# A change to a kernel

A Trainium2 kernel in raw Bass. Each change is traced through the code before it is run; then its result is given, and at the end why.

## The inputs

From the reference program:

~~~python
kernel_name = 'mk_prb_d1_jaxref_r4_c3cc49'
_drawn_inputs = setup_inputs
def setup_inputs(seed: int=0):
    np.random.seed(seed)
    _w = jnp.asarray
    def _L0_attn_setup():
        import jax, jax.numpy as jnp
        import numpy as np
        N_HEAD = 16
        N_EMBED = 512
        N_BLOCK = 512
        THETA = 10000.0
        def _rope_cos_sin(n_head, head_dim):
            freqs = THETA ** (-(jnp.arange(0, head_dim, 2, dtype=jnp.float32) / head_dim))
            t = jnp.arange(n_head, dtype=jnp.float32)
            ang = jnp.outer(t, freqs)
            return (jnp.cos(ang)[None, :, None, :], jnp.sin(ang)[None, :, None, :])
        def _apply_rope(x, cos, sin):
            B, H, T, hd = x.shape
            xp = x.reshape(B, H, T, hd // 2, 2)
            a, b = (xp[..., 0], xp[..., 1])
            out = jnp.stack([a * cos - b * sin, a * sin + b * cos], axis=-1)
            return out.reshape(B, H, T, hd)
        key = jax.random.key(seed)
        ks = jax.random.split(key, 5)
        E = N_EMBED
        x = jax.random.normal(ks[0], (2, 512, E), dtype=jnp.float32)
        s = 1.0 / np.sqrt(E)
        w_attn = jax.random.normal(ks[1], (E, 3 * E), dtype=jnp.float32) * s
        b_attn = jnp.zeros((3 * E,), dtype=jnp.float32)
        w_proj = jax.random.normal(ks[2], (E, E), dtype=jnp.float32) * s
        b_proj = jnp.zeros((E,), dtype=jnp.float32)
        return {'x': x, 'w_attn': w_attn, 'b_attn': b_attn, 'w_proj': w_proj, 'b_proj': b_proj}
    _L0_attn_in = _L0_attn_setup()
    def _L0_ffn_setup():
        import jax, jax.numpy as jnp
        import numpy as np
        TOP_K = 2
        key = jax.random.key(seed)
        k1, k2, k3, k4 = jax.random.split(key, 4)
        B, S, H, I, E = (2, 256, 512, 352, 8)
        hidden_states = jax.random.normal(k1, (B, S, H), dtype=jnp.float32)
        gate_w = jax.random.normal(k2, (E, H), dtype=jnp.float32) * (1.0 / np.sqrt(H))
        w1 = jax.random.normal(k3, (E, 2 * I, H), dtype=jnp.float32) * (1.0 / np.sqrt(H))
        w2 = jax.random.normal(k4, (E, H, I), dtype=jnp.float32) * (1.0 / np.sqrt(I))
        return {'hidden_states': hidden_states, 'gate_w': gate_w, 'w1': w1, 'w2': w2}
    _L0_ffn_in = _L0_ffn_setup()
    _d = {'L0_attn_x': _L0_attn_in['x'], 'L0_attn_w_attn': _L0_attn_in['w_attn'], 'L0_attn_b_attn': _L0_attn_in['b_attn'], 'L0_attn_w_proj': _L0_attn_in['w_proj'], 'L0_attn_b_proj': _L0_attn_in['b_proj'], 'L0_ffn_gate_w': _L0_ffn_in['gate_w'], 'L0_ffn_w1': _L0_ffn_in['w1'], 'L0_ffn_w2': _L0_ffn_in['w2']}
    _x0 = _d['L0_attn_x']
    _d['L0_attn_x'] = jax.random.normal(jax.random.fold_in(jax.random.key(seed), 1), (2, 1024, 512), dtype=_x0.dtype)
    del _x0
    return _d
def setup_inputs(seed=0):
    import zlib
    import numpy as np
    out = dict(_drawn_inputs(seed))
    spreads = {'L0_attn_b_attn': (0.0, 0.8), 'L0_attn_b_proj': (0.0, 0.1)}
    factors = {}
    for name, (base, spread) in spreads.items():
        noise = np.random.default_rng([zlib.crc32(name.encode()), seed]).standard_normal(out[name].shape)
        drawn = base * np.exp(spread * noise) if base else spread * noise
        out[name] = jnp.asarray(drawn.astype(out[name].dtype))
    for name, factor in factors.items():
        out[name] = (out[name] * factor).astype(out[name].dtype)
    return out
~~~

## The kernel

This version passes the check below. Parts that the changes do not touch are left out, as marked.

~~~python
import concourse.bass as bass
from concourse import mybir
import itertools
from contextlib import ExitStack
F32 = mybir.dt.float32
F32R = mybir.dt.float32r
BF16 = mybir.dt.bfloat16
U32 = mybir.dt.uint32
I32 = mybir.dt.int32
ALU = mybir.AluOpType
ACT = mybir.ActivationFunctionType
AX = mybir.AxisListType
P = 128
B, S, D = 2, 1024, 512
T = B * S
H, HD = 16, 32
DK = D // P
CH = 512
NCH = T // CH
TPC = CH // P
NT = T // P
E, I, TOPK = 8, 352, 2
HG = P // HD
NG = H // HG
# ... lines 25 to 28 left out
SLOT_TILES = T * TOPK // P + E - 1
XW = D + 2
PAIR = 2
# ... lines 32 to 34 left out
EARLY = S // P
I_TILES = [(0, 128), (128, 128), (256, 96)]
def as_f32(ap):
    return ap.bitcast(F32)
# ... lines 39 to 47 left out
def project_qkv(nc, keep, scratch, x, w_attn, bias_qk, bias_qk_pair, bias_v, gate_t, rope_cos, rope_sin,
                rope_cos_col, rope_sin_col):
    ctx = ExitStack()
    with ctx:
# ... lines 52 to 57 left out
        turned = [keep["o_t"][:, i, :].rearrange("p (k n) -> p k n", n=D) for i in range(2)]
# ... lines 59 to 99 left out
        RING = 6
# ... lines 101 to 144 left out
        def _(sp):
# ... lines 146 to 152 left out
            def load_w(i):
                lo, hi = parts[i]
                sp.dma_start(w_raw[:, :, lo:hi], w_view[:, :, lo:hi]).then_inc(w_in[i], 16)
# ... lines 156 to 164 left out
            with sp.Fori(0, NCH) as c:
                sp.wait_ge(xn_done, (c + 1) * TPC)
                sp.dma_start(x_raw[:, bass.ds(c * TPC, TPC), 0:D], xn[:]).then_inc(xn_stored, 16)
                sp.wait_ge(v_ones, 1)
                for a in range(TPC):
                    sp.wait_ge(v_ready, c * TPC + (a + 1))
                    sp.dma_start(v_view[:, bass.ds(c * TPC + a, 1), :], st_v[:, a:a + 1].rearrange("p a i h d -> p a (i h d)")).then_inc(v_free[a], 16)
                for i in range(QK_TILES):
                    sp.wait_ge(st_ready, c * QK_TILES + (i + 1 + QK_TILES))
                    sp.dma_start(qk_hi_view[i, :, bass.ds(c * CH, CH)], as_f32(st_hi[:, i % STG, :])).then_inc(st_free[i % STG], 16)
                    sp.dma_start(qk_lo_view[i, :, bass.ds(c * CH, CH)], as_f32(st_lo[:, i % STG, :])).then_inc(st_free[i % STG], 16)
# ... lines 176 to 217 left out
        def _(act):
            act.dma_start(cos_row[:], rope_cos.partition_broadcast(P)).then_inc(rope_in, 16)
            act.dma_start(sin_row[:], rope_sin.partition_broadcast(P)).then_inc(rope_in, 16)
            act.dma_start(gate_raw[:], gate_t.rearrange("(k p) e -> p k e", p=P)).then_inc(gate_in, 16)
            act.dma_start(bias_v_row[:], bias_v.partition_broadcast(P)).then_inc(small_in, 16)
# ... lines 223 to 237 left out
            def qk_high(i):
                lo, hi = parts[1 + i]
                act.wait_ge(sum_done, i + 1)
                nc.scalar.copy(w_hi[:, :, lo:hi], w_raw[:, :, lo:hi]).then_inc(wqk_hi_done, 1)
            def chunk(c):
                first = isinstance(c, int)
# ... lines 244 to 269 left out
        def _(dve):
# ... lines 271 to 275 left out
            def invert(lo, hi, number):
                r, v, t = rstd[:, lo:hi], mean_var[:, lo:hi, 1], newton[:, lo:hi]
                dve.wait_ge(root_done, number)
# ... lines 279 to 283 left out
                dve.wait_ge(rstd_done, number)
# ... lines 285 to 298 left out
            def qk_sum(i):
                w = w_raw[:, :, parts[1 + i][0]:parts[1 + i][1]]
                dve.wait_ge(turn_done, i + 1)
                nc.vector.tensor_tensor(w, w, turned[i], ALU.add).then_inc(sum_done, 1)
            def qk_low(i):
                lo, hi = parts[1 + i]
                dve.wait_ge(wqk_hi_done, i + 1)
                nc.vector.tensor_tensor(w_lo[:, :, lo:hi], w_raw[:, :, lo:hi], as_f32(w_hi[:, :, lo:hi]), ALU.subtract).then_inc(wqk_done, 1)
# ... lines 307 to 314 left out
            nc.vector.tensor_tensor(gate_lo[:], gate_raw[:], as_f32(gate_hi[:]), ALU.subtract).then_inc(wlo_done, 1)
            def link_in_chunk(c, number, ins):
                ins.then_inc(choice, 1)
                dve.wait_ge(choice, c * CHOICE_LINKS + (number + 1))
# ... lines 319 to 355 left out
            def chunk(c):
                first = isinstance(c, int)
# ... lines 358 to 369 left out
                if first:
# ... lines 371 to 373 left out
                    nc.vector.tensor_tensor(bias_rot, bias_rot, bias_tmp, ALU.add).then_inc(bias_done, 1)
# ... lines 375 to 377 left out
                for a in range(TPC):
# ... lines 379 to 382 left out
                    nc.vector.tensor_tensor(st_v[:, a, :, 0:PAIR + 1:PAIR, :], banks[u % RING][:].rearrange(by_pair, h=PAIR, d=HD),
                                            bias_v_row[:].rearrange(by_pair, h=PAIR, d=HD), ALU.add).then_inc(v_ready, 1)
                    if first and a == 0:
                        qk_low(0)
                    if first and a == 1:
                        statistics(2)
                    if first and a == 2:
                        qk_sum(1)
                    if first and a == 3:
# ... lines 392 to 395 left out
                if first:
                    invert(TPC, NT, 2)
                for i in range(QK_TILES):
                    u = U_QK + i
                    dve.wait_ge(hi_done, c * HI + (DK + i + 1))
                    nc.vector.scalar_tensor_tensor(st_lo[:, i % STG, :], banks[u % RING][:], bias_rot[:, i:i + 1],
                                                   as_f32(st_hi[:, i % STG, :]), ALU.add, ALU.subtract).then_inc(st_ready, 1)
                    if first and i == 0:
# ... lines 404 to 409 left out
            with dve.Fori(1, NCH) as c:
                chunk(c)
        @block.tensor
        def _(pe):
# ... lines 414 to 416 left out
            def claim(c, u):
                if u >= RING:
                    sem, per, number = reads[u - RING]
                    pe.wait_ge(sem, c * per + (number + (QK_TILES if sem is st_ready else 0)))
# ... lines 421 to 431 left out
            with pe.Fori(0, NCH) as c:
# ... lines 433 to 464 left out
def route(nc, m, keep, count_banks):
    rank_ps, total_ps = count_banks
    iota_rows = m.sbuf("iota_rows", [P, NT], F32)
    iota_tile = m.sbuf("iota_tile", [1, SLOT_TILES], F32)
    before = m.sbuf("before", [P, P], BF16)
    ones = m.sbuf("ones16", [P, P], BF16)
    mask, both = keep["mask"], keep["both"]
# ... lines 472 to 479 left out
    passed = m.sbuf("passed", [1, SLOT_TILES, E], F32)
    owner = m.sbuf("owner", [1, 2, SLOT_TILES], F32)
# ... lines 482 to 485 left out
    def pool_part(pool):
        nc.gpsimd.iota(iota_rows[:], pattern=[[P, NT]], base=0, channel_multiplier=0,
                       allow_small_or_imprecise_dtypes=True).then_inc(consts, 1)
        nc.gpsimd.iota(iota_tile[:], pattern=[[1, SLOT_TILES]], base=0, channel_multiplier=0,
# ... lines 490 to 496 left out
    def pe_part(pe):
        pe.wait_ge(consts, 4)
        rows = both[:].rearrange("p a e -> p (a e)")
        nc.tensor.matmul(rank_ps[:, 0:NT * E], before[:], rows, start=True, stop=True).then_inc(counted, 1)
        nc.tensor.matmul(total_ps[:, 0:NT * E], ones[:], rows, start=True, stop=True).then_inc(counted, 1)
    def dve_part(dve):
# ... lines 503 to 513 left out
        at, step = 0, 1
        while step < NT:
            now, then = prefix[1 - at], prefix[at]
            link(V.tensor_tensor(now[:, NT // 2:, :], then[:, NT // 2:, :], then[:, NT // 2 - step:NT // 2 - step + NT, :], ALU.add))
            at, step = 1 - at, 2 * step
        upto_tile = prefix[at][:, NT // 2:, :]
        before_tile = prefix[at][:, NT // 2 - 1:NT // 2 - 1 + NT, :]
        link(V.tensor_tensor(over[:], upto_tile[:, NT - 1, :].unsqueeze(2).to_broadcast([P, E, NT]),
                             iota_rows[:].unsqueeze(1).to_broadcast([P, E, NT]), ALU.is_gt))
        link(V.tensor_reduce(tiles[:], over[:], AX.X, ALU.add))
        link(V.tensor_copy(upto[:, 0:1], tiles[:, 0:1]))
        for e in range(1, E):
            link(V.tensor_tensor(upto[:, e:e + 1], upto[:, e - 1:e], tiles[:, e:e + 1], ALU.add))
        link(V.tensor_tensor(base[:], upto[:], tiles[:], ALU.subtract))
        link(V.scalar_tensor_tensor(place[:], base[:].unsqueeze(1).to_broadcast([P, NT, E]), float(P),
                                    before_tile, ALU.mult, ALU.add))
        link(V.tensor_tensor(place[:], rank_ps[:, 0:NT * E].rearrange("p (a e) -> p a e", e=E), place[:], ALU.add))
# ... lines 531 to 533 left out
        link(V.tensor_reduce(slot_f[:].rearrange("p j a -> p (j a)"), picked[:].rearrange("p j a e -> p (j a) e"), AX.X, ALU.add))
        V.tensor_copy(keep["slot"][:], slot_f[:]).then_inc(slots_done, 1)
    def dve_owners(dve):
# ... lines 537 to 542 left out
        link(V.tensor_tensor(passed[:], upto[0:1, :].unsqueeze(1).to_broadcast([1, SLOT_TILES, E]),
                             iota_tile[:].unsqueeze(2).to_broadcast([1, SLOT_TILES, E]), ALU.is_le))
        link(V.tensor_reduce(owner[:, 0, :], passed[:], AX.X, ALU.add))
        link(V.tensor_scalar(owner[:, 1, :], owner[:, 0, :], float(E - 1), None, ALU.min))
        V.tensor_copy(keep["tile_expert"][:], owner[:, 1, :]).then_inc(owners_done, 1)
    return pool_part, pe_part, dve_part, dve_owners, slots_done, owners_done
def experts(nc, keep, scratch, x, b_proj, w1_t, w2_t, out):
    ctx = ExitStack()
    with ctx:
        m = Memory(nc, ctx)
        o_t, tile_expert = keep["o_t"], keep["tile_expert"]
        w1 = m.sbuf("w1", [P, E, DK, 2 * I], F32)
        w2 = m.sbuf("w2", [P, E, len(I_TILES), D], F32)
        wp = keep["w_proj"]
        bp = m.sbuf("bp", [P, D], F32)
        ident = m.sbuf("ident3", [P, P], F32)
        RES = 4
        LATE = NT - EARLY
        res = m.sbuf("res", [P, RES, D], F32)
        rows = m.sbuf("rows", [P, 2, D], F32)
        rows_t = [m.sbuf(f"rows_t{r}", [P, D], F32) for r in range(2)]
        gated = m.sbuf("gated", [P, I], F32)
        hidden = [m.sbuf(f"hidden{r}", [P, I], F32) for r in range(2)]
# ... lines 566 to 573 left out
        bp_in, weights_in = m.sem("bp_in"), [m.sem(f"weights_in{e}") for e in range(E)]
        expert_ready = m.sem("expert_ready")
        res_in = [m.sem(f"res_in{r}") for r in range(RES)]
        biased, proj_full, res_done = m.sem("biased"), m.sem("proj_full"), m.sem("res_done")
        rows_in = [m.sem(f"rows_in{r}") for r in range(2)]
        tag_in = [m.sem(f"tag_in{r}") for r in range(2)]
        acc_started = keep["acc_started"]
        added, stored = m.sem("added"), m.sem("stored")
        carried = m.sem("carried")
        turned, turned_read = m.sem("rows_turned"), m.sem("rows_t_done")
        gu_full, silu_done, hidden_done = m.sem("gu_full"), m.sem("silu_done"), m.sem("hidden_done")
        hid_turned, hid_read = m.sem("hid_turned"), m.sem("hid_t_done")
        y_full, y_read = m.sem("y_full"), m.sem("y_read")
        x_rows = x.rearrange("b (a p) d -> (b a) p d", p=P)
# ... lines 588 to 621 stand in the diff
            sp.wait_ge(stored, 16 * B)
        @block.gpsimd
        def _(pool):
            nc.gpsimd.memset(ident[:], 0.0).then_inc(pool_chain, 1)
            pool.wait_ge(pool_chain, 1)
            nc.gpsimd.affine_select(out=ident[:], in_=ident[:], compare_op=ALU.not_equal, fill=1.0, base=0,
                                    pattern=[[-1, P]], channel_multiplier=1).then_inc(ident_done, 1)
            pool.wait_ge(bp_in, 16)
            for a in range(LATE):
                pool.wait_ge(res_in[a % RES], 16 * (a // RES + 1))
                nc.gpsimd.tensor_tensor(res[:, a % RES, :], res[:, a % RES, :], bp[:], ALU.add).then_inc(biased, 1)
            for e in range(E):
                pool.wait_ge(weights_in[e], 3 * 16)
                pool.sem_inc(expert_ready, 1)
            def load_tag(i, r):
                pool.dma_start(tag[:, r:r + 1, :], in_rows[bass.ds(i, 1), :, D:XW].rearrange("a p d -> p a d")).then_inc(tag_in[r], 16)
            def tile(i, r, half):
                pool.wait_ge(y_read, i + 1)
                if past(i, 1):
                    pool.wait_ge(added, i * 16)
                if past(i, 2):
                    pool.wait_ge(carried, i - 1)
                nc.gpsimd.tensor_tensor(carrier[:, r:r + 1], ident[:, 0:1], ident[:, 0:1], ALU.mult).then_inc(carried, 1)
                pool.indirect_dma_start(out=scratch["acc"], out_offset=bass.IndirectOffsetOnAxis(
                    ap=tag[:, r, 0:1].bitcast(U32), axis=0), in_=y[:, r, :], in_offset=None, compute_op=ALU.add).then_inc(added, 16)
                if not (isinstance(i, int) and i == SLOT_TILES - 1):
                    load_tag(i + 1, 1 - r)
            load_tag(0, 0)
            pool.wait_ge(acc_started, 16 * NT)
            run_tiles(pool, tile)
# ... lines 652 to 658 stand in the diff
                    act.wait_ge(gu_full, 2 * (i - 1))
                nc.scalar.copy(rows_t[r][:], turn_ps[:]).then_inc(turned_read, 1)
            def y_to_sbuf(i, r, half):
                act.wait_ge(y_full, i + 1)
                act.wait_ge(tag_in[r], half * 16 + 16)
                if not early(i):
                    act.wait_ge(added, i * 16 - 16)
                nc.scalar.activation(y[:, r, :], down[r][:], ACT.Copy, scale=tag[:, r, 1:2]).then_inc(y_read, 1)
            def tile(i, r, half):
                if past(i, 2):
                    y_to_sbuf(i - 2, r, half - 1)
                act.wait_ge(gu_full, i * 2 + 1)
                if past(i, 1):
                    act.wait_ge(hidden_done, i)
# ... lines 673 to 687 stand in the diff
        def _(dve):
            for a in range(LATE):
                at = EARLY + a
                dve.wait_ge(proj_full, a + 1)
                dve.wait_ge(biased, a + 1)
                nc.vector.tensor_tensor(o_t[:, :, at * P:(at + 1) * P], gu[a % 2][a // 2 % 2][:].rearrange("p (g t) -> p g t", t=P),
                                        res[:, a % RES, :].rearrange("p (g t) -> p g t", t=P), ALU.add).then_inc(res_done, 1)
            def hidden_to_sbuf(i, r):
                dve.wait_ge(hid_turned, i + 1)
                if not early(i):
                    dve.wait_ge(y_full, i - 1)
                nc.vector.tensor_copy(hidden_t[r][:, 0:2, :], hid_ps[:, 0:2 * P].rearrange("p (k t) -> p k t", t=P))
                nc.vector.tensor_copy(hidden_t[r][0:I - 2 * P, 2, :], hid_ps[0:I - 2 * P, 2 * P:3 * P]).then_inc(hid_read, 1)
            def tile(i, r, half):
                if not (isinstance(i, int) and i == 0):
                    hidden_to_sbuf(i - 1, 1 - r)
                dve.wait_ge(silu_done, i + 1)
                dve.wait_ge(gu_full, i * 2 + 2)
                if not early(i):
                    dve.wait_ge(hid_turned, i - 1)
                nc.vector.tensor_tensor(hidden[r][:], gu[r][1][:, 0:I], gated[:], ALU.mult).then_inc(hidden_done, 1)
            run_tiles(dve, tile)
            hidden_to_sbuf(SLOT_TILES - 1, 0)
        @block.tensor
        def _(pe):
            def turn_rows(i, r, half):
                pe.wait_ge(rows_in[r], (half + 1) * 16)
                if not (isinstance(i, int) and i == 0):
                    pe.wait_ge(turned_read, i)
                for k in range(DK):
                    last = nc.tensor.transpose(turn_ps[:, k * P:(k + 1) * P], rows[:, r, k * P:(k + 1) * P], ident[:])
                last.then_inc(turned, 1)
            def up(i, r, e, j):
                for k in range(DK):
                    last = nc.tensor.matmul(gu[r][j][:, 0:I], rows_t[r][:, k * P:(k + 1) * P],
                                            w1[:, bass.ds(e, 1), k, j * I:(j + 1) * I].rearrange("p o n -> p (o n)"),
                                            start=(k == 0), stop=(k == DK - 1))
                last.then_inc(gu_full, 1)
            def turn_hidden(i, r):
                pe.wait_ge(hidden_done, i + 1)
                if not (isinstance(i, int) and i == 0):
                    pe.wait_ge(hid_read, i)
                for k, (at, n) in enumerate(I_TILES):
                    last = nc.tensor.transpose(hid_ps[0:n, k * P:(k + 1) * P], hidden[r][:, at:at + n], ident[:])
                last.then_inc(hid_turned, 1)
            def down_product(i, r, e):
                pe.wait_ge(hid_read, i + 1)
                if not early(i):
                    pe.wait_ge(y_read, i - 1)
                for k, (at, n) in enumerate(I_TILES):
                    last = nc.tensor.matmul(down[r][:], hidden_t[r][0:n, k, :],
                                            w2[0:n, bass.ds(e, 1), k, :].rearrange("p o n -> p (o n)"),
                                            start=(k == 0), stop=(k == len(I_TILES) - 1))
                last.then_inc(y_full, 1)
            def expert_of(i):
                return pe.value_load(tile_expert[0:1, bass.ds(i, 1)], min_val=0, max_val=E - 1)
            def tile(i, r, half):
                if past(i, 2):
                    before = expert_of(i - 2)
                e = expert_of(i)
                if past(i, 2):
                    down_product(i - 2, r, before)
                pe.wait_ge(turned_read, i + 1)
                if past(i, 2):
                    pe.wait_ge(hidden_done, i - 1)
                else:
                    pe.wait_ge(res_done, LATE)
                pe.wait_ge(expert_ready, e + 1)
                up(i, r, e, 0)
                if past(i, 1):
                    turn_hidden(i - 1, 1 - r)
                if not (isinstance(i, int) and i == SLOT_TILES - 1):
                    turn_rows(i + 1, 1 - r, half if r == 0 else half + 1)
                up(i, r, e, 1)
            pe.wait_ge(ident_done, 1)
            for a in range(LATE):
                at = EARLY + a
                if a >= 4:
                    pe.wait_ge(res_done, a - 3)
                if a == LATE - 1:
                    turn_rows(0, 0, 0)
                for g in range(NG):
                    last = nc.tensor.matmul(gu[a % 2][a // 2 % 2][:], o_t[:, g, at * P:(at + 1) * P], wp[:, g, :],
                                            start=(g == 0), stop=(g == NG - 1))
                last.then_inc(proj_full, 1)
            run_tiles(pe, tile)
            down_product(SLOT_TILES - 2, 1, expert_of(SLOT_TILES - 2))
            turn_hidden(SLOT_TILES - 1, 0)
            down_product(SLOT_TILES - 1, 0, expert_of(SLOT_TILES - 1))
def attend(nc, keep, scratch, x, w_proj, b_proj):
    PAIRS = HG // PAIR
    SETS = B * PAIRS
    ROUNDS = NG * SETS
    TQ = S // P
# ... lines 782 to 788 stand in the diff
    steps = [(c, j) for c in range(NC) for j in range((c + 1) * TPC)]
    NS = len(steps)
    diagonals = [k for k, (c, j) in enumerate(steps) if j >= c * TPC]
    units = [(h, t, c) for h in range(PAIR) for t in range(TQ) for c in range(t // TPC + 1)]
    NU = len(units)
    BATCH = 2
    NB = NS // BATCH
    PER = NU // NB
    RING = 3
# ... lines 798 to 800 left out
    PAGE = HG * S // P
    SLOTS = ROUNDS * NU
    TURN_SLOT = NU - LEAD + TURN_LAG
    def unit_at(slot):
        n, u = divmod(slot + LEAD, NU)
        return (n, u) if n < ROUNDS else None
    def turn_at(slot):
        n, rest = divmod(slot - TURN_SLOT, NU)
        return n if rest == 0 and 0 <= n < ROUNDS else None
# ... lines 810 to 815 left out
    place_of = {what: at for at, what in enumerate(places)}
    ctx = ExitStack()
    with ctx:
        m = Memory(nc, ctx)
        q_st = [m.sbuf(f"q_stack{i}", [P, PAIR, S], F32R) for i in range(SETS)]
        k_st = [m.sbuf(f"k_stack{i}", [P, PAIR, S], F32R) for i in range(SETS)]
        v_st = [m.sbuf(f"v_ones{i}", [P, TQ, PAIR + 1, HD], F32) for i in range(SETS)]
        probs = m.sbuf("probs", [P, PR, PAIR, CH], F32)
# ... lines 824 to 826 left out
        share_rows = m.sbuf("share_rows", [P, S], F32)
        mx = [m.sbuf(f"mx{i}", [P, PAIR, TQ], F32) for i in range(2)]
        mx_far = m.sbuf("mx_far", [P, PAIR, TQ - TPC], F32)
        masked_scores = [m.sbuf(f"masked_scores{r}", [P, CH], F32) for r in range(RING)]
        row_hi = m.sbuf("row_hi", [PAIR * TQ, P], F32R)
        row_lo = m.sbuf("row_lo", [PAIR * TQ, P], F32R)
# ... lines 833 to 836 left out
        o_t = keep["o_t"]
        res = keep["x_rows"][:, 0:EARLY, 0:D]
        bp = m.sbuf("bp_early", [P, D], F32)
# ... lines 840 to 844 left out
        w_proj_in = m.sem("w_proj_in")
# ... lines 846 to 848 left out
        qk_in = [m.sem(f"qk_in{i}") for i in range(SETS)]
        v_in = [m.sem(f"v_in{i}") for i in range(SETS)]
        row_in = m.sem("row_in")
        m_full, m_free = m.sem("m_full"), m.sem("m_free")
        far_done, mx_done, turned = m.sem("mx_far_done"), m.sem("mx_done"), m.sem("mx_turned")
# ... lines 854 to 856 left out
        pv_done = m.sem("pv_done")
# ... lines 858 to 862 left out
        bp_in, res_in, biased = m.sem("bp_early_in"), m.sem("res_early_in"), m.sem("biased_early")
        proj_full, res_done = m.sem("proj_early_full"), m.sem("res_early_done")
        acc_rows = scratch["acc"][0:T, :].rearrange("(a p) (g t) -> a p g t", p=P, t=P)
        QK_LOADS = 6
        OUTS = 2 * PAIR
        def stack_rows(name):
            return scratch[name].rearrange("(r h d) t -> r d h t", r=2, d=HD)
        v_rows = scratch["v"].rearrange("(a p) (i n) -> p a i n", p=P, n=(PAIR + 1) * HD)
        totals_flat = scratch["totals"].rearrange("s h t -> s (h t)").rearrange("s (p k) -> s p k", p=P)
        shares_flat = scratch["shares"].rearrange("s h t -> s (h t)").rearrange("s (p k) -> s p k", p=P)
        route_pool, route_pe, route_dve, route_owners, slots_done, owners_done = route(nc, m, keep, scores_t[0:2])
        block = ctx.enter_context(nc.Block())
        def set_of(n):
            return n % SETS, n // SETS
        def span_of(n):
            i, g = set_of(n)
            return g * B + i // PAIRS
        def stage_of(n, c):
            return (n * NC + c) % STAGES, (n * NC + c) // STAGES
# ... lines 882 to 904 stand in the diff
                for at, row in ((3 * HD, row_hi), (3 * HD + 1, row_lo)):
                    sp.dma_start(as_f32(q_st[i][at:at + 1, :, :].rearrange("o h (i t) -> o (h i) t", t=P)),
                                 as_f32(row[:])).then_inc(row_in, 16)
            def sort_out(n, c):
                i, g = set_of(n)
                b, pair = i // PAIRS, i % PAIRS
                slot, _ = stage_of(n, c)
                sp.wait_ge(staged, n * NC + c + 1)
                for h in range(PAIR):
                    head = pair * PAIR + h
                    sp.dma_start(scratch["totals"][span_of(n), head:head + 1, c * CH:(c + 1) * CH],
                                 stage[slot][(h + 1) * HD:(h + 1) * HD + 1, :]).then_inc(stage_out[slot], 16)
                for h in range(PAIR):
                    head = pair * PAIR + h
                    sp.dma_start(o_t[head * HD:(head + 1) * HD, g, b * S + c * CH:b * S + (c + 1) * CH],
                                 stage[slot][3 * h * HD:(3 * h + 1) * HD, :]).then_inc(stage_out[slot], 16)
# ... lines 921 to 923 left out
                sp.dma_start(totals[:], totals_flat[span]).then_inc(totals_in, 16)
            def store_shares(span):
                sp.wait_ge(shares_done, span + 1)
                sp.dma_start(shares_flat[span], shares[:]).then_inc(shares_out, 16)
            def spread_shares(span):
                sp.wait_ge(shares_out, 16 * (span + 1))
                if span:
                    sp.wait_ge(scaled, span)
# ... lines 932 to 954 stand in the diff
                    spread_shares(n // PAIRS - 1)
                if n % PAIRS == 0 and n:
                    load_totals(n // PAIRS - 1)
                sort_out(n, 0)
                if n + 1 < ROUNDS:
                    rows(n + 1)
                if n % PAIRS == 0 and n:
                    store_shares(n // PAIRS - 1)
            sort_out(ROUNDS - 1, NC - 1)
# ... lines 964 to 966 left out
            for a in range(EARLY):
                sp.wait_ge(res_done, a + 1)
                sp.dma_start(acc_rows[a], o_t[:, :, a * P:(a + 1) * P]).then_inc(keep["acc_started"], 16)
        @block.gpsimd
        def _(pool):
            route_pool(pool)
            nc.gpsimd.iota(keep["x_rows"][:, :, D].bitcast(U32), pattern=[[P, NT]], base=0, channel_multiplier=1).then_inc(numbered, 1)
# ... lines 974 to 986 left out
            for i in range(SETS):
                nc.gpsimd.memset(as_f32(k_st[i][3 * HD:STACK, :, :]), -1.0).then_inc(minus_ones, 1)
            def scatter(number):
                j, a = divmod(number, NT)
                if a == 0:
                    if j:
                        pool.wait_ge(scattered, 16 * j * NT)
                    nc.gpsimd.tensor_copy(keep["x_rows"][:, :, D + 1], keep["weight"][:, j, :]).then_inc(weighted, 1)
                    pool.wait_ge(weighted, j + 1)
                pool.indirect_dma_start(out=scratch["routed"], out_offset=bass.IndirectOffsetOnAxis(
                    ap=keep["slot"][:, j, a:a + 1], axis=0), in_=keep["x_rows"][:, a, :], in_offset=None).then_inc(scattered, 16)
            sent = iter(range(TOPK * NT))
            pool.wait_ge(slots_done, 1)
            def scale_span(span):
                g, b = span // B, span % B
                part = o_t[:, g, b * S:(b + 1) * S]
                pool.wait_ge(share_rows_in, 16 * HG * (span + 1))
                for slot, uses in last_stage_uses(span):
                    pool.wait_ge(stage_out[slot], 16 * OUTS * uses)
                nc.gpsimd.tensor_tensor(part, part, share_rows[:], ALU.mult).then_inc(scaled, 1)
            for n in range(ROUNDS):
                for k in range(NS):
# ... lines 1009 to 1015 stand in the diff
                        pool.wait_ge(exp_done, (n * NS + k + 1) * PAIR)
# ... lines 1017 to 1030 stand in the diff
            pool.wait_ge(scaled, SPANS)
        @block.scalar
        def _(act):
            def row_high(n):
                act.wait_ge(turned, n + 1)
                if n:
                    act.wait_ge(row_in, n * 32)
                nc.scalar.copy(row_hi[:], mb[place_of["turn", n, 0] % RING][0:PAIR * TQ, 0:P]).then_inc(row_hi_done, 1)
            def stage_bank(n, c):
                slot, uses = stage_of(n, c)
                act.wait_ge(pv_done, n * NS + (c + 1) * (c + 2) // 2 * TPC)
# ... lines 1042 to 1050 stand in the diff
                    for h in range(PAIR):
                        e = PAIR * step + h
                        act.wait_ge(st_full, e + 1)
                        if h == 0 and step >= PR:
                            act.wait_ge(pv_done, step - PR + 1)
# ... lines 1056 to 1061 stand in the diff
                        stage_bank(n, 0)
            stage_bank(ROUNDS - 1, NC - 1)
            act.wait_ge(w_proj_in, 16)
        @block.vector
        def _(dve):
            def unit(n, u):
                h, t, c = units[u]
                w = min(CH, (t + 1) * P - c * CH)
                bank = place_of["unit", n, u] % RING
# ... lines 1071 to 1073 left out
                if t // TPC == c:
                    nc.vector.tensor_tensor_reduce(out=masked_scores[bank][:, 0:w], in0=scores, in1=mask_m[:, CH - w:CH],
                                                   scale=1.0, scalar=NEG, op0=ALU.add, op1=ALU.max,
# ... lines 1077 to 1079 left out
            def join(n):
                dve.wait_ge(m_free, (n + 1) * NU)
                far = mx[n % 2][:, :, TPC:TQ]
                nc.vector.tensor_tensor(far, far, mx_far[:], ALU.max).then_inc(mx_done, 1)
            def row_low(n):
                dve.wait_ge(row_hi_done, n + 1)
                nc.vector.tensor_tensor(row_lo[:], mb[place_of["turn", n, 0] % RING][0:PAIR * TQ, 0:P], as_f32(row_hi[:]),
# ... lines 1087 to 1104 left out
            for n in range(ROUNDS):
                for u in range(NU):
                    ahead(n * NU + u)
                    if u == (NB - 1) * PER - 1 and n % PAIRS == 0 and n:
                        share(n // PAIRS - 1)
                if n == 1:
                    route_owners(dve)
            for a in range(EARLY):
                dve.wait_ge(proj_full, a + 1)
                dve.wait_ge(biased, a + 1)
                nc.vector.tensor_tensor(o_t[:, :, a * P:(a + 1) * P], proj_banks[a % len(proj_banks)][:].rearrange("p (g t) -> p g t", t=P),
                                        res[:, a, :].rearrange("p (g t) -> p g t", t=P), ALU.add).then_inc(res_done, 1)
# ... lines 1117 to 1119 left out
        def _(pe):
            def claim(at):
                if at < RING:
                    return
                what, n, u = places[at - RING]
# ... lines 1125 to 1128 left out
            def unit(n, u):
                h, t, c = units[u]
                i, g = set_of(n)
                w = min(CH, (t + 1) * P - c * CH)
                at = place_of["unit", n, u]
                if u == 0:
                    pe.wait_ge(qk_in[i], (g + 1) * 16 * QK_LOADS)
                claim(at)
                nc.tensor.matmul(mb[at % RING][:, 0:w], q_st[i][0:3 * HD, h, t * P:(t + 1) * P],
                                 k_st[i][0:3 * HD, h, c * CH:c * CH + w], start=True, stop=True).then_inc(m_full, 1)
            def turn(n):
                at = place_of["turn", n, 0]
                pe.wait_ge(mx_done, n + 1)
                claim(at)
                nc.tensor.transpose(mb[at % RING][0:PAIR * TQ, 0:P], mx[n % 2][:].rearrange("p h i -> p (h i)"), ident[:]).then_inc(turned, 1)
            def scores(n, k, h):
                c, j = steps[k]
                i, _ = set_of(n)
# ... lines 1147 to 1149 left out
                e = PAIR * (n * NS + k) + h
# ... lines 1151 to 1155 left out
                last = nc.tensor.matmul(out[:, 0:w], k_st[i][0:STACK, h, j * P:(j + 1) * P],
                                        q_st[i][0:STACK, h, t0:t0 + w], start=True, stop=not diag)
# ... lines 1158 to 1160 left out
            def values(n, k):
                c, j = steps[k]
                i, g = set_of(n)
                w = min(CH, (c + 1) * CH - j * P)
                if k == 0:
                    pe.wait_ge(v_in[i], (g + 1) * 16)
# ... lines 1167 to 1170 left out
                else:
                    pe.wait_ge(exp_done, (n * NS + k + 1) * PAIR)
                for h in range(PAIR):
                    last = nc.tensor.matmul(o_acc[c][2 * HD * h:2 * HD * (h + 1), CH - w:CH], v_st[i][:, j, h:h + 2, :].rearrange("p o d -> p (o d)"),
                                            probs[:, k % PR, h, 0:w], start=(j == 0), stop=(j == (c + 1) * TPC - 1))
                last.then_inc(pv_done, 1)
# ... lines 1177 to 1185 left out
            pe.wait_ge(minus_ones, SETS)
            pe.wait_ge(slots_done, 1)
            for k in range(BATCH):
                for h in range(PAIR):
                    scores(0, k, h)
            for n in range(ROUNDS):
                for s in range(NB):
                    for x in range(BATCH * PAIR):
                        k, h = (s + 1) * BATCH + x // PAIR, x % PAIR
                        if k < NS:
                            scores(n, k, h)
                        elif n + 1 < ROUNDS:
                            scores(n + 1, k - NS, h)
# ... lines 1199 to 1201 left out
            pe.wait_ge(w_proj_in, 16)
            pe.wait_ge(scaled, SPANS - 1)
            pe.wait_ge(exp_done, ROUNDS * NS * PAIR)
            pe.wait_ge(m_free, ROUNDS * NU)
            pe.wait_ge(row_lo_done, ROUNDS)
            for a in range(EARLY):
                if a >= len(proj_banks):
                    pe.wait_ge(res_done, a - len(proj_banks) + 1)
                for g in range(NG):
                    last = nc.tensor.matmul(proj_banks[a % len(proj_banks)][:], o_t[:, g, a * P:(a + 1) * P], keep["w_proj"][:, g, :],
                                            start=(g == 0), stop=(g == NG - 1))
                last.then_inc(proj_full, 1)
def attention_and_experts(nc, x, w_attn, bias_qk, bias_qk_pair, bias_v, w_proj, b_proj, gate_t, w1_t, w2_t,
                          rope_cos, rope_sin, rope_cos_col, rope_sin_col, out):
    scratch = {
        "qk_hi": nc.dram_tensor("qk_hi", [2 * D, T], F32).ap(),
        "qk_lo": nc.dram_tensor("qk_lo", [2 * D, T], F32).ap(),
        "v": nc.dram_tensor("v_all", [T, VW], F32).ap(),
        "routed": nc.dram_tensor("routed", [CLEAR_TILES * P, XW], F32).ap(),
        "acc": nc.dram_tensor("acc", [T + P, D], F32).ap(),
        "totals": nc.dram_tensor("totals_all", [NG * B, HG, S], F32).ap(),
        "shares": nc.dram_tensor("shares_all", [NG * B, HG, S], F32).ap(),
    }
    ctx = ExitStack()
    with ctx:
        m = Memory(nc, ctx)
        keep = {
            "o_t": m.sbuf("o_t", [P, NG, T], F32),
            "w_proj": m.sbuf("w_proj", [P, NG, D], F32),
            "slot": m.sbuf("slot", [P, TOPK, NT], U32),
            "weight": m.sbuf("weight", [P, TOPK, NT], F32),
            "tile_expert": m.sbuf("tile_expert", [1, SLOT_TILES], I32),
            "acc_started": m.sem("acc_started"),
        }
        with ExitStack() as until_attended:
            m = Memory(nc, until_attended)
            keep["x_rows"] = m.sbuf("x_rows", [P, NT, XW], F32)
            keep["mask"] = m.sbuf("mask", [P, TOPK, NT, E], F32)
            keep["both"] = m.sbuf("both", [P, NT, E], BF16)
            project_qkv(nc, keep, scratch, x, w_attn, bias_qk, bias_qk_pair, bias_v, gate_t, rope_cos, rope_sin,
                        rope_cos_col, rope_sin_col)
            attend(nc, keep, scratch, x, w_proj, b_proj)
        experts(nc, keep, scratch, x, b_proj, w1_t, w2_t, out)
def kernel(L0_attn_x, L0_attn_w_attn, L0_attn_b_attn, L0_attn_w_proj, L0_attn_b_proj, L0_ffn_gate_w, L0_ffn_w1, L0_ffn_w2):
# ... lines 1246 to 1248 left out
    half = HD // 2
    freqs = np.float32(10000.0) ** (-(np.arange(0, HD, 2, dtype=np.float32) / np.float32(HD)))
    angle = np.outer(np.arange(H, dtype=np.float32), freqs).astype(np.float32)
    cos = np.repeat(np.cos(angle).reshape(-1), 2).astype(np.float32)
    sin = (np.repeat(np.sin(angle).reshape(-1), 2) * np.tile([-1.0, 1.0], H * half)).astype(np.float32)
# ... lines 1254 to 1258 left out
    laid_out = {
        "x": L0_attn_x, "w_attn": L0_attn_w_attn, "bias_qk": columns(b_qk), "bias_qk_pair": columns(pair),
        "bias_v": b[2 * D:], "w_proj": L0_attn_w_proj, "b_proj": L0_attn_b_proj,
        "gate_t": np.asarray(L0_ffn_gate_w).T, "w1_t": np.asarray(L0_ffn_w1).transpose(0, 2, 1),
        "w2_t": np.asarray(L0_ffn_w2).transpose(0, 2, 1), "rope_cos": cos, "rope_sin": sin,
# ... lines 1264 to 1275 left out
~~~

## The check

Each version is built for the chip and then run in the instruction-level simulator with its race detector on. The run must end, and the outputs must be finite and agree with the reference within bounds. A version can fail by a data race, a semaphore race, a deadlock, NaN or inf, wrong values, a read of memory that it has not written, or a refusal by the build. The simulator fills memory that was never written with NaN and refuses most reads of bytes that still belong to an earlier tile.

## Change 1, to the kernel above

~~~diff
--- before.py
+++ after.py
@@ -588,34 +588,26 @@
         in_rows = scratch["routed"].rearrange("(a p) d -> a p d", p=P)
         acc_rows = scratch["acc"][0:T, :].rearrange("(a p) (g t) -> a p g t", p=P, t=P)
         block = ctx.enter_context(nc.Block())
-        def run_tiles(engine, tile, start=0):
-            for i in range(start, 4):
+        def run_tiles(engine, tile, tail=1):
+            for i in range(4):
                 tile(i, i % 2, i // 2)
-            with engine.Fori(2, (SLOT_TILES - 1) // 2) as pairs:
+            with engine.Fori(2, (SLOT_TILES - tail) // 2) as pairs:
                 tile(pairs * 2, 0, pairs)
                 tile(pairs * 2 + 1, 1, pairs)
-            tile(SLOT_TILES - 1, 0, (SLOT_TILES - 1) // 2)
+            for i in range(SLOT_TILES - tail, SLOT_TILES):
+                tile(i, i % 2, i // 2)
         def past(i, least):
             return not isinstance(i, int) or i >= least
         def early(i):
             return isinstance(i, int) and i < 2
         @block.sync
         def _(sp):
-            def tile(i, r, half):
-                if not early(i):
-                    sp.wait_ge(turned, i - 1)
-                sp.dma_start(rows[:, r:r + 1, :], in_rows[bass.ds(i, 1), :, 0:D].rearrange("a p d -> p a d")).then_inc(rows_in[r], 16)
-            tile(0, 0, 0)
-            tile(1, 1, 0)
-            for a in range(LATE + RES - 1):
-                if a < LATE:
-                    sp.dma_start(res[:, a % RES, :], x_rows[EARLY + a]).then_inc(res_in[a % RES], 16)
-                if a >= RES - 1:
-                    done = a - (RES - 1)
-                    at = EARLY + done
-                    sp.wait_ge(res_done, done + 1)
-                    sp.dma_start(acc_rows[at], o_t[:, :, at * P:(at + 1) * P]).then_inc(acc_started, 16)
-            run_tiles(sp, tile, 2)
+            for e in range(E):
+                if e:
+                    sp.wait_ge(res_done, min(2 * e, LATE))
+                sp.dma_start(w1[:, e], w1_t[e].rearrange("(k p) n -> p k n", p=P)).then_inc(weights_in[e], 16)
+                sp.dma_start(w2[:, e, 0:2, :], w2_t[e, 0:2 * P, :].rearrange("(k p) n -> p k n", p=P)).then_inc(weights_in[e], 16)
+                sp.dma_start(w2[0:I - 2 * P, e, 2, :], w2_t[e, 2 * P:I, :]).then_inc(weights_in[e], 16)
             sp.wait_ge(added, 16 * SLOT_TILES)
             for b in range(B):
                 sp.dma_start(out[b], scratch["acc"][b * S:(b + 1) * S, :]).then_inc(stored, 16)
@@ -652,7 +644,10 @@
             pool.wait_ge(added, 16 * SLOT_TILES)
         @block.scalar
         def _(act):
-            act.dma_start(bp[:], b_proj.partition_broadcast(P)).then_inc(bp_in, 16)
+            def load_rows(i, r):
+                act.dma_start(rows[:, r:r + 1, :], in_rows[bass.ds(i, 1), :, 0:D].rearrange("a p d -> p a d")).then_inc(rows_in[r], 16)
+            def load_res(a):
+                act.dma_start(res[:, a % RES, :], x_rows[EARLY + a]).then_inc(res_in[a % RES], 16)
             def rows_to_sbuf(i, r):
                 act.wait_ge(turned, i + 1)
                 if not early(i):
@@ -673,15 +668,23 @@
                 nc.scalar.activation(gated[:], gu[r][0][:, 0:I], ACT.Silu).then_inc(silu_done, 1)
                 if not (isinstance(i, int) and i == SLOT_TILES - 1):
                     rows_to_sbuf(i + 1, 1 - r)
-            for e in range(E):
-                if e:
-                    act.wait_ge(res_done, min(3 * e - 1, LATE))
-                if e == E // 2:
+                if not (isinstance(i, int) and i + 3 >= SLOT_TILES):
+                    load_rows(i + 3, 1 - r)
+            act.dma_start(bp[:], b_proj.partition_broadcast(P)).then_inc(bp_in, 16)
+            for a in range(RES):
+                load_res(a)
+            load_rows(0, 0)
+            load_rows(1, 1)
+            for a in range(LATE):
+                if a == LATE - 1:
                     rows_to_sbuf(0, 0)
-                act.dma_start(w1[:, e], w1_t[e].rearrange("(k p) n -> p k n", p=P)).then_inc(weights_in[e], 16)
-                act.dma_start(w2[:, e, 0:2, :], w2_t[e, 0:2 * P, :].rearrange("(k p) n -> p k n", p=P)).then_inc(weights_in[e], 16)
-                act.dma_start(w2[0:I - 2 * P, e, 2, :], w2_t[e, 2 * P:I, :]).then_inc(weights_in[e], 16)
-            run_tiles(act, tile)
+                    load_rows(2, 0)
+                at = EARLY + a
+                act.wait_ge(res_done, a + 1)
+                act.dma_start(acc_rows[at], o_t[:, :, at * P:(at + 1) * P]).then_inc(acc_started, 16)
+                if a + RES < LATE:
+                    load_res(a + RES)
+            run_tiles(act, tile, 3)
             y_to_sbuf(SLOT_TILES - 2, 1, (SLOT_TILES - 2) // 2)
             y_to_sbuf(SLOT_TILES - 1, 0, (SLOT_TILES - 1) // 2)
         @block.vector
@@ -782,7 +785,9 @@
     NC = S // CH
     STACK = 3 * HD + 2
     HIGH_STEP = 8
+    FIRST_LOAD = 4
     SENT_PER_ROUND = 5
+    BIAS_ROUND = 10
     LEAD = 36
     TURN_LAG = 2
     LOW_LAG = 1
@@ -882,23 +887,22 @@
         def last_stage_uses(span):
             last = PAIRS * (span + 1) * NC
             return [(slot, (last - 1 - slot) // STAGES + 1) for slot in range(STAGES)]
+        def set_heads(n):
+            i, g = set_of(n)
+            first = g * HG + i % PAIRS * PAIR
+            return i, i // PAIRS, slice(first, first + PAIR)
+        def load_part(queue, n, part, number):
+            i, b, heads = set_heads(n)
+            stack, r, (hi0, hi1, lo) = ((q_st[i], 0, (0, 2, 1)), (k_st[i], 1, (0, 1, 2)))[part]
+            at, name = ((hi0, "qk_hi"), (lo, "qk_lo"), (hi1, "qk_hi"))[number]
+            queue.dma_start(as_f32(stack[at * HD:(at + 1) * HD, :, :]),
+                            stack_rows(name)[r, :, heads, b * S:(b + 1) * S]).then_inc(qk_in[i], 16)
+        def load_v(queue, n):
+            i, b, heads = set_heads(n)
+            queue.dma_start(v_st[i][:].rearrange("p a h d -> p a (h d)"),
+                            v_rows[:, b * TQ:(b + 1) * TQ, heads.start // PAIR, :]).then_inc(v_in[i], 16)
         @block.sync
         def _(sp):
-            def set_heads(n):
-                i, g = set_of(n)
-                first = g * HG + i % PAIRS * PAIR
-                return i, i // PAIRS, slice(first, first + PAIR)
-            def load_qk(n):
-                i, b, heads = set_heads(n)
-                toks = slice(b * S, (b + 1) * S)
-                for part, r, (hi0, hi1, lo) in ((q_st[i], 0, (0, 2, 1)), (k_st[i], 1, (0, 1, 2))):
-                    for at, name in ((hi0, "qk_hi"), (lo, "qk_lo"), (hi1, "qk_hi")):
-                        sp.dma_start(as_f32(part[at * HD:(at + 1) * HD, :, :]),
-                                     stack_rows(name)[r, :, heads, toks]).then_inc(qk_in[i], 16)
-            def load_v(n):
-                i, b, heads = set_heads(n)
-                sp.dma_start(v_st[i][:].rearrange("p a h d -> p a (h d)"),
-                             v_rows[:, b * TQ:(b + 1) * TQ, heads.start // PAIR, :]).then_inc(v_in[i], 16)
             def rows(n):
                 i, _ = set_of(n)
                 sp.wait_ge(row_lo_done, n + 1)
@@ -932,23 +936,15 @@
                 for h in range(HG):
                     sp.dma_start(share_rows[h * HD:(h + 1) * HD, :],
                                  scratch["shares"][span, h, :].partition_broadcast(HD)).then_inc(share_rows_in, 16)
-            load_qk(0)
-            load_qk(1)
-            load_v(0)
-            load_v(1)
-            load_qk(2)
+            for n in range(SETS - 1):
+                for number in range(3):
+                    load_part(sp, n, 1, number)
             rows(0)
-            load_v(2)
             for n in range(ROUNDS):
-                if n == ROUNDS // 2 - 1:
+                if n == BIAS_ROUND - 1:
                     sp.wait_ge(scattered, 16 * TOPK * NT)
                     sp.dma_start(bp[:], b_proj.partition_broadcast(P)).then_inc(bp_in, 16)
                     sp.dma_start(res, x[0].rearrange("(a p) d -> p a d", p=P)).then_inc(res_in, 16)
-                if n + SETS - 1 < ROUNDS:
-                    if n:
-                        sp.wait_ge(pv_done, n * NS)
-                    load_qk(n + SETS - 1)
-                    load_v(n + SETS - 1)
                 if n:
                     sort_out(n - 1, NC - 1)
                 if n % PAIRS == 1 and n > PAIRS:
@@ -1009,7 +1005,7 @@
                     if n == 0:
                         pool.wait_ge(exp_done, (k + 1) * PAIR)
                         scatter(next(sent))
-                    elif k == TPC:
+                    elif k == TPC and n % PAIRS == 0:
                         for number in itertools.islice(sent, SENT_PER_ROUND):
                             scatter(number)
                     if n and k in diagonals:
@@ -1017,14 +1013,14 @@
                         p = probs[:, k % PR, :, 0:P]
                         nc.gpsimd.affine_select(out=p, in_=p, compare_op=ALU.is_ge, fill=0.0, base=0,
                                                 pattern=[[0, PAIR], [1, P]], channel_multiplier=-1).then_inc(masked, 1)
-                    if k == TPC - 1 and n % PAIRS == 1 and n > PAIRS:
+                    if k == TPC + 1 and n % PAIRS == 1 and n > PAIRS:
                         scale_span(n // PAIRS - 1)
-                    if k == TPC and n >= ROUNDS - EARLY:
-                        a = n - (ROUNDS - EARLY)
-                        if a == 0:
+                    if k == TPC and n >= BIAS_ROUND and n % PAIRS == 0:
+                        if n == BIAS_ROUND:
                             pool.wait_ge(bp_in, 16)
                             pool.wait_ge(res_in, 16)
-                        nc.gpsimd.tensor_tensor(res[:, a, :], res[:, a, :], bp[:], ALU.add).then_inc(biased, 1)
+                        for a in range(3 * (n - BIAS_ROUND) // PAIRS, min(EARLY, 3 * (n - BIAS_ROUND) // PAIRS + 3)):
+                            nc.gpsimd.tensor_tensor(res[:, a, :], res[:, a, :], bp[:], ALU.add).then_inc(biased, 1)
             assert next(sent, None) is None
             scale_span(SPANS - 1)
             pool.wait_ge(scattered, 16 * TOPK * NT)
@@ -1042,9 +1038,21 @@
                 if uses:
                     act.wait_ge(stage_out[slot], 16 * OUTS * uses)
                 nc.scalar.copy(stage[slot][:], o_acc[c][:]).then_inc(staged, 1)
+            def load_piece(n, piece):
+                if piece < 6:
+                    load_part(act, n, piece % 2, piece // 2)
+                else:
+                    load_v(act, n)
+            for n in range(SETS - 1):
+                for number in range(3):
+                    load_part(act, n, 0, number)
+                if n:
+                    load_v(act, n - 1)
+            load_v(act, SETS - 2)
             row_high(0)
-            act.dma_start(keep["w_proj"][:], w_proj.rearrange("(g p) d -> p g d", p=P)).then_inc(w_proj_in, 16)
             for n in range(ROUNDS):
+                if n == SETS:
+                    act.dma_start(keep["w_proj"][:], w_proj.rearrange("(g p) d -> p g d", p=P)).then_inc(w_proj_in, 16)
                 for k, (c, j) in enumerate(steps):
                     w = min(CH, (c + 1) * CH - j * P)
                     step = n * NS + k
@@ -1056,6 +1064,10 @@
                         nc.scalar.activation(probs[:, k % PR, h, 0:w], scores_t[e % RING][:, 0:w], ACT.Exp).then_inc(exp_done, 1)
                     if k == HIGH_STEP and n + 1 < ROUNDS:
                         row_high(n + 1)
+                    if FIRST_LOAD <= k < FIRST_LOAD + 7 and n + SETS - 1 < ROUNDS:
+                        if k == FIRST_LOAD and n:
+                            act.wait_ge(pv_done, n * NS)
+                        load_piece(n + SETS - 1, k - FIRST_LOAD)
                     if k == 2 * BATCH - 1 and n:
                         stage_bank(n - 1, NC - 1)
                     if k == TPC + 2 * BATCH - 1:
~~~

### Trace

1. Hunks in order.
 - `run_tiles`: `start` becomes `tail`, with peeled last tiles.
 - Experts' sync: `w1`/`w2` loads (`weights_in`) arrive; row, `res` and `acc_rows` transfers leave.
 - Experts' scalar: `res`, `rows`, `acc_rows` DMAs arrive (`res_in`, `rows_in`, `acc_started`); weight loads leave.
 - Attend constants: `FIRST_LOAD`, `BIAS_ROUND`.
 - Attend sync: Q, K, V loads become `load_part`/`load_v`; the loop's `pv_done` wait leaves; the `bp`/`res` load moves to round 9.
 - Attend pool: scatter schedule, `scale_span` at k=5, bias adds by threes.
 - Attend scalar: Q/V preloads, seven pieces per round, `w_proj` at round 4.

2. Constants. SLOT_TILES = 2048·2/128+7 = 39, LATE = 8, RES = 4. SETS = 4, ROUNDS = 16, NS = 12, NU = 24, PAIRS = 2, TPC = 4.

3. `run_tiles`. With tail=1, `Fori(2, 19)` gives tiles 4..37, then 38 with r=0, half=19. With tail=3, `Fori(2, 18)` gives 4..35, then 36 (0, 18), 37 (1, 18), 38 (0, 19). All 39 run once with the same r and half on each engine.

4. Can `load_rows(i + 3, 1 - r)` overwrite rows still being transposed? Just before it, `rows_to_sbuf(i + 1, 1 - r)` does `act.wait_ge(turned, i + 1)` with its own argument, so `turned >= i+2` and tile i+1 has left slot (i+1)%2. Trip i=0: tile 3 into slot 1 after turned>=2. Trip i=20: tile 23 into slot 1 after turned>=22. Last, i=35: tile 38 into slot 0 after turned>=37. For 36..38 `i + 3 >= SLOT_TILES` skips the load. The loads of 0 and 1 precede everything, and 2 goes to slot 0 after `rows_to_sbuf(0, 0)`. PE's `(half + 1) * 16` for tile 2 is called with half+1=1, so it asks 32: loads 0 and 2. Each slot has one load in flight, because `turned` follows the PE's wait on the former one. Closed.

5. Projection start of experts. Act issues `bp`, res 0..3, rows 0 and 1, then per a waits `res_done >= a+1`, stores `acc_rows[8+a]` and reloads slot a%4 with a+4. The slot's reader (DVE) counts `res_done`, so the overwrite is ordered; `res_in[a % RES]` reaches 16, then 32, as pool asks. At a=7 act waits `turned >= 1` before `res_done >= 8`. PE does `turn_rows(0, 0, 0)` at its own a=7, needing `res_done >= 4` and `rows_in[0] >= 16`, both met without act. No cycle. `acc_started`: 8 early plus 8 late stores make 256, pool's wait.

6. Does that earlier copy of `turn_ps` meet PE's projection into `gu` in one bank? The Trainium skill's PSUM page makes two engines on one bank and quadrant an error. PE already keeps `turn_ps` and `gu` as separate tensors, and each fills whole-bank-sized outputs of 512 fp32. The allocations are among omitted lines; nothing printed makes them share.

7. Weights on sync. Waits are `res_done` 2, 4, 6, 8, 8, 8, 8, all reached without sync. Three DMAs per expert meet pool's `3 * 16`. PE waits `expert_ready >= e+1`; pool raises it in order e. Sync then waits for all adds before reading `acc`. Closed.

8. Attend preloads. For n=0..2 sync issues three K pieces and act three Q pieces: 96 on `qk_in[n]`. PE asks `(g + 1) * 16 * 6` = 96, met only by all six, so the mixed queues are harmless. `load_v` covers 0, 1, 2. Section order: number 0,1,2 gives Q at 0 (hi), 1 (lo), 2 (hi) and K at 0 (hi), 2 (lo), 1 (hi), the same placement as the removed code.

9. Loop loads. Round n issues pieces at k=4..10 for round n+3, into set (n-1)%4. Readers of that set are round n-1. `act.wait_ge(pv_done, n * NS)` at k=4 covers its values and, by PE order, its scores and units; the PSUM and tensor pages state that matmuls complete in program order. At n=0 set 3 is fresh. Middle n=7: wait 84, load round 10 into set 2. Last n=12: round 15. Piece 6 is V; six others give 96. Can the wait hang? `stage_bank(n - 1, 1)` at k=3 already waits (n-1)·12+12, the same value. Units of round n+3 begin at PE slot 12 of round n+1, after act's round-n pieces. No cycle.

10. The removed sync `pv_done` wait also stood before `rows(n + 1)`, which writes `q_st` rows 96 and 97. Is round n-3's score read still ordered? `rows` waits `row_lo_done`, which follows `row_hi_done`, `turned`, and PE's `turn(n+1)`. That turn follows units gated by `qk_in` of loads issued after `pv_done` reached (n-2)·12, covering round n-3. Closed.

11. Scatters. Round 0 sends 12, then 5 at rounds 2, 4, 6, 8: 12+20 = 32, exactly TOPK·NT, so the assert holds. Sync at n=9 waits 512 and then overwrites `x_rows[:, 0:8, 0:D]`. Pool's round 8, k=4 needs `exp_done` only; act's progress there needs staging sync has already handled in its loop trips up to 8, `rows(9)` included. No cycle.

12. Biases. n=10: a 0..2; n=12: 3..5; n=14: 6, 7. Eight adds in order; `bp_in` and `res_in` are awaited at n=10 after the sync issue at n=9. DVE's `biased >= a+1` fits.

13. `scale_span` at k=5, n=3,5,..,15. Diagonal steps are 0..3 and 8..11. Pool stops at k=5 with round n's first four masks done. It needs `spread_shares`, which follows `sort_out(n-1, 1)`, staged by act at k=3 after round n-1's values. Act reaches k=3 without masks 8..11. `spread_shares(span)` waits `scaled >= span`, done two rounds before. Closed.

14. `w_proj` at n=4 is first used after `w_proj_in` 16, which PE and act both await.

15. Weighing: no fault found. The riskiest access is act's reload of a live Q/K/V set, closed by `act.wait_ge(pv_done, n * NS)`; next is `load_rows(i + 3, ...)`, closed by the `turned` wait in `rows_to_sbuf`. A pass is forecast; the omitted lines leave a small doubt.

Verdict before the run: it passes the check (chance of passing: 88 in 100).

### Result

The version passed the check.

## Why change 1 passed

A near version deadlocked:

~~~text
DeadlockException: Deadlock detected!
simulate(): machine quiescent with 33 timeline(s) still parked — deadlock:
  core 0 I-1218: parked on SemWait { wait: SyncWait { sync_type: semaphore, id: 153, ant_name: Some("scattered"), wait_mode: sem_ge_imm, wait_value: Some(512), wait_reg: None }, receive_overhead_ns: 0 }
  core 0 I-1679: parked on SemWait { wait: SyncWait { sync_type: semaphore, id: 188, ant_name: Some("share_rows_in"), wait_mode: sem_ge_imm, wait_value: Some(192), wait_reg: None }, receive_overhead_ns: 8 }
[cut]
~~~

From that version to this one:

~~~diff
--- before.py
+++ after.py
@@ -788,4 +788,5 @@
     FIRST_LOAD = 4
     SENT_PER_ROUND = 5
+    BIAS_ROUND = 10
     LEAD = 36
     TURN_LAG = 2
@@ -941,5 +942,5 @@
             rows(0)
             for n in range(ROUNDS):
-                if n == ROUNDS // 2 - 1:
+                if n == BIAS_ROUND - 1:
                     sp.wait_ge(scattered, 16 * TOPK * NT)
                     sp.dma_start(bp[:], b_proj.partition_broadcast(P)).then_inc(bp_in, 16)
@@ -1015,10 +1016,10 @@
                     if k == TPC + 1 and n % PAIRS == 1 and n > PAIRS:
                         scale_span(n // PAIRS - 1)
-                    if k == TPC and n >= ROUNDS - EARLY:
-                        a = n - (ROUNDS - EARLY)
-                        if a == 0:
+                    if k == TPC and n >= BIAS_ROUND and n % PAIRS == 0:
+                        if n == BIAS_ROUND:
                             pool.wait_ge(bp_in, 16)
                             pool.wait_ge(res_in, 16)
-                        nc.gpsimd.tensor_tensor(res[:, a, :], res[:, a, :], bp[:], ALU.add).then_inc(biased, 1)
+                        for a in range(3 * (n - BIAS_ROUND) // PAIRS, min(EARLY, 3 * (n - BIAS_ROUND) // PAIRS + 3)):
+                            nc.gpsimd.tensor_tensor(res[:, a, :], res[:, a, :], bp[:], ALU.add).then_inc(biased, 1)
             assert next(sent, None) is None
             scale_span(SPANS - 1)
~~~

The easiest place to break was the order between sync and pool. This change thins the scatters: 12 in round 0, then 5 in each of rounds 2, 4, 6 and 8, so the 32nd is issued only in round 8. Sync's `sp.wait_ge(scattered, 16 * TOPK * NT)` asks 512.

In the near version that wait stood at `n == ROUNDS // 2 - 1`, trip 7. Pool had then issued 12 + 15 = 27 scatters, at most 432. To reach round 8, pool must pass `scale_span(2)` in round 7 at k = 5, which waits `16 * HG * (span + 1)` = 192 on `share_rows_in`. Sync issues the loads that meet this in `spread_shares(n // PAIRS - 1)`, later in the same trip 7. Each waited for the other. The message prints both waits, `scattered` 512 and `share_rows_in` 192; it prints no engine, but the values fit sync and pool, and the list is cut.

`if n == BIAS_ROUND - 1:` moves the wait to trip 9, after trip 7 has spread span 2 and pool can issue round 8's scatters. Pool's `bp_in` and `res_in` waits move to round 10 with it, and the eight bias adds go 3, 3, 2. The rule, that no wait may precede on its queue what its increment depends on, comes from the code. The simulator pass settles nothing about the chip.

The trace in hindsight. Step 11 decided it: it counted 32 scatters ending in round 8 and set them against the trip 9 wait. Its support is incomplete.

Step 11 is false in "needs `exp_done` only": pool reaches round 8 only past `scale_span(2)` in round 7, which waits `share_rows_in` 192, from sync's trip 7, and `stage_out`. Step 13 examined that wait but never set it beside the `scattered` wait, so the real cycle was only partly closed.

Step 5 is false in "both met without act": `rows_in[0]` comes from act's `load_rows(0, 0)`, and `res_done` 4 needs act's `load_res(0..3)`, both issued earlier.

Step 6 rested on left-out allocations.

To carry over. When a change spreads increments over later loop rounds, check that the queue waiting for the full count does not, later in the same trip, issue what the incrementing queue must have before its last increments.
